# A change to a kernel

A Trainium2 kernel in raw Bass. Each change is traced through the code before it is run; then its result is given, and at the end why.

## The inputs

From the reference program:

~~~python
kernel_name = 'mk_gnn_preln_d4_gnn_r16_098c9e'
~~~

The reference program's inputs, by name, type and shape:

~~~text
x: float32 [3125, 256]
src: int32 [103125]
dst: int32 [103125]
edge_weight: float32 [103125]
L0_gnn_W1: float32 [256, 256]
L0_gnn_W2: float32 [256, 256]
L0_gnn_b: float32 [256]
L1_gnn_W: float32 [256, 256]
L1_gnn_b: float32 [256]
L1_gnn_W1: float32 [256, 256]
L1_gnn_b1: float32 [256]
L1_gnn_W2: float32 [256, 256]
L1_gnn_b2: float32 [256]
L2_gnn_W0: float32 [256, 256]
L2_gnn_b0: float32 [256]
L2_gnn_W1: float32 [256, 256]
L2_gnn_b1: float32 [256]
L2_gnn_gamma: float32 [256]
L2_gnn_beta: float32 [256]
L3_gnn_W: float32 [256, 256]
L3_gnn_attn_l: float32 [4, 64]
L3_gnn_attn_r: float32 [4, 64]
~~~

## The kernel

This version passes the check below. Parts that the changes do not touch are left out, as marked.

~~~python
import concourse.bass as bass
from concourse import mybir
import math
from contextlib import ExitStack
F32 = mybir.dt.float32
I32 = mybir.dt.int32
BF16 = mybir.dt.bfloat16
ALU = mybir.AluOpType
ACT = mybir.ActivationFunctionType
AX = mybir.AxisListType
P = 128
N = 3125
D = 256
NT = -(-N // P)
NP = NT * P
E = 103125
EC = -(-E // P)
# ... lines 18 to 21 left out
G = 26
# ... lines 23 to 25 left out
QB = -(-EC // P)
# ... lines 27 to 36 left out
def skewed(eng, n, main, late=None, begun=False):
    late = late or (lambda k, s, r: None)
    if not begun:
        main(0, 0, 0)
    with eng.Fori(0, (n - 1) // 2) as i:
        main(2 * i + 1, 1, i)
        late(2 * i, 0, i)
        main(2 * i + 2, 0, i + 1)
        late(2 * i + 1, 1, i)
    if n % 2 == 0:
        main(n - 1, 1, n // 2 - 1)
        late(n - 2, 0, n // 2 - 1)
# ... lines 49 to 61 stand in the diff
    def do(self, ins):
        self.n += 1
        ins.then_inc(self.sem, 1)
    def after(self):
        self.eng.wait_ge(self.sem, self.rounds + self.n)
# ... lines 67 to 76 left out
def build(nc, x_in, src, dst, ew, iota, dstg, vecs, cols, w0, w1, w2, w3, out):
    ctx = ExitStack()
    sems = {}
    def sem(name):
        if name not in sems:
            sems[name] = ctx.enter_context(nc.semaphore(name))
        return sems[name]
    with ctx:
        def sb(name, shape, dt=F32, c=ctx):
            return c.enter_context(nc.sbuf_tensor(name, shape, dt))
# ... lines 87 to 90 left out
        psum = ctx.enter_context(nc.psum_tensor("psum", [P, 8, 512], F32))
        xs = sb("xs", [P, NT, D])
        hx = sb("hx", [P, NT, D + 1])
        ident = sb("ident", [P, P])
# ... lines 95 to 113 left out
        shared.vecs, shared.cols, shared.w0 = vecs, cols, w0
# ... lines 115 to 117 left out
        shared.psum, shared.xs = psum, xs
        shared.hx, shared.ident, shared.rso = hx, ident, rso
# ... lines 120 to 124 left out
            shared.acc = sb("acc", [P, NT, D], F32, both)
# ... lines 126 to 131 left out
def phase_edges_and_l0(nc, sem, sb, a):
    psum, xs, hx, ident, rso, dinv = a.psum, a.xs, a.hx, a.ident, a.rso, a.dinv
# ... lines 134 to 136 left out
    acc, wz, wo, bz = a.acc, a.wz, a.wo, a.bz
    ctx = ExitStack()
    with ctx:
# ... lines 140 to 152 left out
        tk = buf("tk", [P, 2, NT, P, 2])
        zero = tk[:, 1, :, :, :].rearrange("p j d c -> p (j d c)")
        region = buf("region", [P, 3, NP])
        cs = region[:, 0, :].rearrange("p (j d) -> p j d", j=NT)
        ct = region[:, 1, :].rearrange("p (j s) -> p j s", j=NT)
        wt = region[:, 2, :].rearrange("p (j s) -> p j s", j=NT)
        srci, dsti, dst1, dst64, dst512, key, fl, sent, red = pieces(
            region[:, :, :].rearrange("p a n -> p (a n)"), (I32, EC), (I32, EC), (I32, EC), (I32, EC), (I32, EC),
            (F32, EC), (F32, 3, EC), (F32, EC), (F32, 3, P))
        t0, t1, f0 = fl[:, 0, :].bitcast(I32), fl[:, 1, :].bitcast(I32), fl[:, 2, :]
# ... lines 163 to 165 left out
        io2, hlo, lob, hib = pieces(hx[:, :, :].rearrange("p t d -> p (t d)"), (BF16, P, G), (BF16, 2, P, G),
                                    (BF16, EC), (BF16, EC))
        wl1, hhi, wsp, dstg = pieces(tk[:, 0, :, :, :].rearrange("p j d c -> p (j d c)"), (F32, 4, D),
                                     (BF16, 2, 4, NT * G), (BF16, 3, EC), (I32, GS * P // 4))
        hhi = hhi.rearrange("p s a (n c) -> p s a n c", n=NT)
# ... lines 171 to 176 left out
        identb = buf("identb", [P, P], BF16)
        zbb = buf("zbb", [P, 512], BF16)
# ... lines 179 to 183 left out
        needf, need = buf("needf", [1, NT]), buf("need", [1, NT], I32)
        clr = buf("clr", [1, NGS], I32)
        gm = buf("gm", [P, NT])
        wl0 = buf("wl0", [P, 4, D])
        hk = buf("hk", [P, D])
        q = buf("q", [P, D])
        ab = buf("ab", [P, 2, D])
        abT = buf("abT", [P, 4, P])
        e1 = buf("e1", [P, D])
        e2 = buf("e2", [P, D])
        sq = buf("sq", [P, D])
# ... lines 195 to 198 left out
        g1 = buf("g1", [P, D])
        st1, mv1 = buf("st1", [P, 6]), buf("mv1", [P, 2])
# ... lines 201 to 212 stand in the diff
        def blocks_of(eng):
            eng.wait_ge(sem("shift"), 1)
# ... lines 215 to 217 left out
        def _(eng):
# ... lines 219 to 228 left out
            eng.dma_start(xs[:, 0:NT - 1, :], a.x_in[0:(NT - 1) * P, :].rearrange("(t p) d -> p t d", p=P)).then_inc(sem("ldx"), 16)
            eng.dma_start(xs[0:N - (NT - 1) * P, NT - 1, :], a.x_in[(NT - 1) * P:N, :]).then_inc(sem("ldx"), 16)
            eng.dma_start(wl0[:, :, :], a.w0.rearrange("(c p) o -> p c o", p=P)).then_inc(sem("ld3"), 16)
            eng.dma_start(wl1, a.w1[0:2 * D, :].rearrange("(c p) o -> p c o", p=P)).then_inc(sem("ld3"), 16)
            eng.dma_start(wo[:, :, :], a.w1[2 * D:3 * D, :].rearrange("(c p) o -> p c o", p=P)).then_inc(sem("ld3"), 16)
            eng.dma_start(col[:, :], a.cols).then_inc(sem("ld3"), 16)
# ... lines 235 to 237 left out
            def clear(k, s, r):
# ... lines 239 to 241 left out
                eng.dma_start(tz[bass.ds(k, 1), :, :].rearrange("a p c -> (a p) c"), zero).then_inc(sem(f"ztab{s}"), 16)
            skewed(eng, NT, clear)
            eng.wait_ge(sem("ztab0"), 16 * (NT - NT // 2))
            eng.sem_inc(sem("cleared"), 1)
# ... lines 246 to 252 stand in the diff
                    n = eng.value_load(need[0:1, bass.ds(k, 1)], min_val=1, max_val=NGS)
                eng.wait_ge(sem("done"), n)
                eng.sem_inc(sem("pass"), 1)
                src_ap = tz[bass.ds(k, 1), :, :].rearrange("a p c -> (a p) c")
# ... lines 257 to 265 stand in the diff
                eng.wait_ge(sem(n), 16 * NT)
        @block.gpsimd
        def _(eng):
            n = [0]
            def do(ins):
                n[0] += 1
                ins.then_inc(sem("pool"), 1)
# ... lines 273 to 278 left out
            eng.memset(xs[:, NT - 1, :], 0.0).then_inc(sem("zero"), 1)
# ... lines 280 to 282 left out
            eng.tensor_copy(identb[:, :], ident[:, :]).then_inc(sem("const"), 1)
# ... lines 284 to 286 left out
            for g in range(NGS):
                if GS * g % P == 0:
                    eng.wait_ge(sem("cols"), GS * g // P + 1)
                tiles = eng.value_load(clr[0:1, g:g + 1], min_val=1, max_val=NT)
                eng.wait_ge(sem("cleared"), tiles)
                eng.sem_inc(sem("pass"), 1)
# ... lines 293 to 299 left out
        @block.vector
        def _(eng):
# ... lines 302 to 318 stand in the diff
            do(eng.tensor_copy(hib, t0))
            after()
            eng.wait_ge(sem("ldr"), 48)
            do(eng.tensor_tensor(fl[:, 0, :], dsti, dst1, ALU.is_gt))
            do(eng.tensor_tensor(fl[:, 1, :], dsti, dst64, ALU.is_equal))
            do(eng.tensor_tensor(fl[:, 2, :], dsti, dst512, ALU.is_equal))
# ... lines 325 to 344 left out
            def dedupe(c):
# ... lines 346 to 355 left out
                def weigh(m, b):
                    eng.wait_ge(sem("eq"), 8 * (c * blocks + b) + m + 1)
                    eng.wait_ge(sem("wf"), 8 * (c * blocks + b) + m + 1)
                    eng.tensor_tensor(many(wF[:, m % 2, :]), many(eq[:, m % 2, 0, :]),
                                      overlap(ewin[:, s, SB * m:SB * m + P]), ALU.mult).then_inc(sem("we"), 1)
                eng.wait_ge(sem(f"base{s}"), 32 * (c // 2) + 32)
                with eng.Fori(0, blocks) as b:
# ... lines 363 to 369 left out
                    eng.sem_inc(sem(f"free{s}"), 1)
# ... lines 371 to 380 left out
                eng.wait_ge(sem("turned"), c + 1)
# ... lines 382 to 386 left out
                eng.sem_inc(sem("cols"), 1)
# ... lines 388 to 399 left out
            do(eng.tensor_scalar(endi[:, :, :], endi[:, :, :], 7, None, ALU.logical_shift_right))
            after()
            do(eng.tensor_copy(ends[:, :, :], endi[:, :, :]))
            after()
# ... lines 404 to 409 stand in the diff
            do(eng.tensor_tensor(within[:, 1, :, :], tile_k, group_g(ends[:, 1, :]), ALU.is_ge))
            after()
            do(eng.tensor_tensor(within[:, 0, :, :], within[:, 0, :, :], within[:, 1, :, :], ALU.mult))
            after()
            do(eng.tensor_tensor(within[:, 0, :, :], within[:, 0, :, :], group_g(io[0:1, 1:NGS + 1]), ALU.mult))
# ... lines 415 to 419 left out
            eng.sem_inc(sem("need"), 1)
# ... lines 421 to 429 left out
            def onehot(g, s, r):
                cols = lambda t: t[:, bass.ds(G * g, G)].unsqueeze(1)
                if not (isinstance(g, int) and g == 0):
                    eng.wait_ge(sem("hfree"), g)
                eng.tensor_tensor(hlo[:, s, :, :], cols(lob).to_broadcast([P, P, G]), io2, ALU.is_equal).then_inc(sem("hot"), 1)
                do(eng.tensor_tensor(hhi[:, s, 0, :, :], cols(hib).to_broadcast([P, NT, G]), io2[:, 0:NT, :], ALU.is_equal))
                after()
                for n in range(3):
# ... lines 438 to 445 stand in the diff
            eng.wait_ge(sem("deg"), 1)
            php = ph.rearrange("p (a n) -> p a n", a=4)
            do(eng.tensor_scalar(od2[:, 0, :], php[:, 0, :], 1.0, None, ALU.max))
            do(eng.tensor_scalar(od3[:, 1, :], php[:, 1, :], 1.0, None, ALU.add))
# ... lines 450 to 466 left out
            do(eng.tensor_tensor(od3[:, 1, :], shift[:, :], rso[:, :], ALU.mult))
            do(eng.memset(hx[:, :, D:D + 1], 1.0))
            after()
            eng.sem_inc(sem("scaled"), 1)
            eng.wait_ge(sem("fold"), 1)
            do(eng.tensor_copy(wz[:, :, :].rearrange("p c o -> p (c o)"), pwz))
# ... lines 473 to 479 stand in the diff
            eng.sem_inc(sem("ab"), 2)
# ... lines 481 to 499 stand in the diff
                    do(eng.tensor_scalar(msk[:, :], pq[:, D:D + 1], 0.0, None, ALU.is_gt))
                    after()
                    eng.wait_ge(sem("hk"), k + 1)
                    do(eng.tensor_tensor(ab[:, 0, :], q[:, :], hk[:, :], ALU.add))
# ... lines 504 to 522 stand in the diff
                    do(eng.scalar_tensor_tensor(out=e2[:, :], in0=e1[:, :], scalar=0.01, in1=e1[:, :], op0=ALU.mult, op1=ALU.max))
# ... lines 524 to 530 stand in the diff
                    do(eng.reciprocal(nrm[:, 3:4], nrm[:, 2:3]))
                    after()
                    do(eng.scalar_tensor_tensor(out=row(xs, k), in0=e2[:, :], scalar=nrm[:, 3:4], in1=row(xs, k),
                                                op0=ALU.mult, op1=ALU.add))
                    after()
                    eng.sem_inc(sem("pass"), 1)
                    do(eng.bn_stats(st1[:, :], row(xs, k)))
                    after()
                    eng.sem_inc(sem("pass"), 1)
# ... lines 540 to 547 stand in the diff
                    do(eng.tensor_tensor(ln1[:, 2:3], ln1[:, 1:2], one(dinv), ALU.mult))
                    after()
                    do(eng.scalar_tensor_tensor(out=ln1[:, 3:4], in0=mv1[:, 0:1], scalar=-1.0, in1=ln1[:, 2:3],
                                                op0=ALU.mult, op1=ALU.mult))
# ... lines 552 to 560 stand in the diff
            eng.wait_ge(sem("pool"), 4)
            for d in (keyflat[0:EP], keyflat[KF + EP:KF + 2 * EP]):
                eng.dma_start(kf(d), sent).then_inc(sem("flat"), 16)
            for d, w in ((keyflat[EP:KF], 1), (keyflat[KF + 2 * EP:KF + 2 * EP + TAIL * EC], TAIL)):
                eng.dma_start(d.rearrange("(p c) -> p c", p=w), sent[0:w, :]).then_inc(sem("flat"), 16)
            eng.wait_ge(sem("key"), 1)
            eng.dma_start(kf(keyflat[KF:KF + EP]), key).then_inc(sem("flat"), 16)
            eng.wait_ge(sem("flat"), 80)
            blocks = blocks_of(eng)
            def windows(c):
                s, e = c % 2, c * P * P
                cut = lambda t, off: t[off:off + P * P].rearrange("(p e) -> p e", e=P)
                def window(t, off):
                    base = t[bass.ds(off, P)]
                    return bass.AP(tensor=base.tensor, offset=base.offset, ap=[[P, P], [1, P + SH - 1]])
                if c > 1:
                    eng.wait_ge(sem("cols"), c - 1)
                eng.dma_start(kb[:, s, :], cut(keyflat, KF + e)).then_inc(sem(f"base{s}"), 16)
                eng.dma_start(ewb[:, s, :], cut(a.ew, e)).then_inc(sem(f"base{s}"), 16)
                with eng.Fori(0, blocks) as b:
                    eng.wait_ge(sem(f"free{s}"), (c // 2) * blocks + b + 1)
                    for to, t, off in ((win[:, s, 0, :], keyflat, SH * b + (KF + e + 1)),
                                       (win[:, s, 1, :], keyflat, (KF + e - SH) - SH * b),
# ... lines 584 to 589 stand in the diff
            eng.activation(od3[:, 0, :], od2[:, 0, :], ACT.Sqrt).then_inc(sem("stat_r"), 1)
# ... lines 591 to 598 stand in the diff
                   .then_inc(sem("u"), 1)
# ... lines 600 to 637 stand in the diff
            eng.wait_ge(sem("const"), 1)
            eng.wait_ge(sem("run"), 1)
            eng.transpose(pg[0:1, 0:P], st[:, 5:6], ident[:, :]).then_inc(sem("run_t"), 1)
            eng.wait_ge(sem("run"), 2)
            for i in range(2):
                last = eng.transpose(pg[0:1, 4 * NGS * i:4 * NGS * (i + 1)], gmm[:, i:i + 1], ident[0:4 * NGS, 0:4 * NGS])
            last.then_inc(sem("run_t"), 1)
            blocks = blocks_of(eng)
            def dedupe(c):
                def zeros(st, sp):
                    return [mm(t, identb[:, :], zbb[:, :], st, sp) for t in (pF, pB, pW)]
                def same(m, b):
                    eng.wait_ge(sem("eq"), 8 * (c * blocks + b) + m + 1)
                    for f, p in ((0, pF), (1, pB)):
                        for h in range(SB * P // 512):
                            last = mm(p, identb[:, :], eq[:, m % 2, f, 512 * h:512 * h + 512], False, False)
                    last.then_inc(sem("ef"), 1)
                def weights(m, b):
                    eng.wait_ge(sem("we"), 8 * (c * blocks + b) + m + 3)
                    for h in range(SB * P // 512):
                        last = mm(pW, ident[:, :], wF[:, m % 2, 512 * h:512 * h + 512], False, False)
                    last.then_inc(sem("wf"), 1)
                first = zeros(True, False)
                if c == 0:
                    first[1].then_inc(sem("ef"), 2)
                    first[2].then_inc(sem("wf"), 2)
                with eng.Fori(0, blocks) as b:
                    same(0, b)
                    for m in range(1, SH // SB):
                        same(m, b)
                        weights(m - 1, b)
                    weights(SH // SB - 1, b)
                zeros(False, True)[2].then_inc(sem("sums"), 1)
                eng.wait_ge(sem("red"), c + 1)
                for i in range(3):
# ... lines 673 to 689 stand in the diff
                    mm(pwz[:, m * D:(m + 1) * D], wl1[:, c, m * P:(m + 1) * P], wl1[:, 2 + c, :], c == 0, c == 1)
            for m in range(2):
# ... lines 692 to 739 stand in the diff
    with ExitStack() as ctx:
        s_ = lambda n: sem("l1_" + n)
        gT = sb("gT", [P, 2, 2, 4 * P], F32, ctx)
        hT = sb("hT", [P, 2, 2, 4 * P], F32, ctx)
        pT = [psum[:, 2 * u:2 * u + 2, :] for u in range(2)]
        pZ, pD = psum[:, 4:6, :], psum[:, 6:8, :]
# ... lines 746 to 750 left out
        def _(eng):
            def turn(n):
                eng.wait_ge(s_("y"), n + 1)
                if n > 1:
                    eng.wait_ge(s_("gTa"), n - 1)
                    eng.wait_ge(s_("gTv"), n - 1)
                for c in range(2):
                    for i, t in enumerate(tiles(n)):
                        last = eng.transpose(pT[n % 2][:, c, i * P:(i + 1) * P], acc[:, t, c * P:(c + 1) * P], ident[:, :])
                last.then_inc(s_("T"), 1)
# ... lines 761 to 791 left out
        def _(eng):
            def take(n):
                eng.wait_ge(s_("T"), n + 1)
                if n > 1:
                    eng.wait_ge(s_("Z"), n - 1)
                eng.activation(gT[:, n % 2, 0, 0:width(n)], pT[n % 2][:, 0, 0:width(n)], ACT.Copy).then_inc(s_("gTa"), 1)
            take(0)
            for n in range(NB):
# ... lines 800 to 804 left out
                eng.activation(hT[:, n % 2, 0, 0:width(n)], pZ[:, 0, 0:width(n)], ACT.Relu, bias=bz[:, 0:1]).then_inc(s_("hTa"), 1)
        @block.vector
        def _(eng):
# ... lines 808 to 812 left out
            def take(n):
                eng.wait_ge(s_("T"), n + 1)
                if n > 1:
                    eng.wait_ge(s_("Z"), n - 1)
                eng.tensor_copy(gT[:, n % 2, 1, 0:width(n)], pT[n % 2][:, 1, 0:width(n)]).then_inc(s_("gTv"), 1)
            def add(n):
                for i, t in enumerate(tiles(n)[::2]):
                    two = slice(t, min(NT, t + 2))
                    eng.wait_ge(s_("D"), t // 2 + 1)
                    eng.tensor_tensor(xs[:, two, :].rearrange("p t d -> p (t d)"), xs[:, two, :].rearrange("p t d -> p (t d)"),
                                      pD[:, i, 0:(two.stop - t) * D], ALU.add).then_inc(s_("x"), 1)
# ... lines 824 to 843 left out
def phase_l2(nc, sem, sb, a, f):
    psum, xs, hx, ident = a.psum, a.xs, a.hx, a.ident
    flat2 = lambda t: t.rearrange("p a d -> p (a d)")
    with ExitStack() as ctx:
# ... lines 848 to 876 left out
        def _(eng):
            eng.dma_start(w[:, :, :], a.w2.rearrange("(c p) o -> p c o", p=P)).then_inc(s_("par"), 16)
            eng.dma_start(b1[:, :], a.vecs[3:4, :].to_broadcast([P, D])).then_inc(s_("par"), 16)
            eng.dma_start(col[:, :], a.cols).then_inc(s_("par"), 16)
# ... lines 881 to 894 left out
        def _(eng):
            eng.wait_ge(s_("edge"), 1)
            eng.partition_all_reduce(f.edges[:, :], f.edge[:, :], P, bass.bass_isa.ReduceOp.max).then_inc(s_("edges"), 1)
        @block.scalar
        def _(eng):
# ... lines 900 to 902 left out
            for t in range(NT):
                eng.activation(hx[:, t, 0:D], xs[:, t, :], ACT.Relu, bias=sh[:, t:t + 1], scale=rs[:, t:t + 1]).then_inc(s_("h"), 1)
# ... lines 905 to 914 left out
            def relu(g):
                part = slice(4 * g * P, 4 * g * P + real(g))
                for o in range(2):
                    eng.activation(yT[:, o, part], yT[:, o, part], ACT.Relu, bias=B[:, o:o + 1], scale=A[:, o:o + 1]).then_inc(s_("r"), 1)
            def feats(t):
                eng.wait_ge(s_("F"), t + 1)
                eng.activation(f.ftx[:, t, :, 0:HD], pF[:, t % 2, 0:D].rearrange("p (h d) -> p h d", h=H), ACT.Copy)
                eng.activation(f.sc[:, t, :], pF[:, t % 2, D:D + 2 * H], ACT.Copy).then_inc(s_("sc"), 1)
            def deviation(g):
                eng.wait_ge(s_("v"), g + 1)
                part = slice(4 * g, 4 * g + len(tiles(g)))
                eng.activation(sd[:, part], a.mv[:, part, 1], ACT.Sqrt, bias=a.eps[:, :]).then_inc(s_("sd"), 1)
# ... lines 927 to 929 left out
            for g in range(NQ):
                eng.wait_ge(s_("ln"), g + 2)
                for t in tiles(g):
                    eng.activation(hx[:, t, 0:D], xs[:, t, :], ACT.Relu, bias=sh[:, t:t + 1], scale=rs[:, t:t + 1]).then_inc(s_("h"), 1)
# ... lines 934 to 942 left out
        def _(eng):
            mm = lambda o, l, r_, st, sp: eng.matmul(o, l, r_, start=st, stop=sp, skip_group_check=True)
            def turn(t):
                eng.wait_ge(s_("h"), t + 1)
                if t > 1:
                    eng.wait_ge(s_("hT"), t - 1)
                for c in range(2):
                    last = eng.transpose(pA[:, t % 2, c * P:(c + 1) * P], hx[:, t, c * P:(c + 1) * P], ident[:, :])
                last.then_inc(s_("T"), 1)
# ... lines 952 to 964 left out
            for n in range(NQ * JC):
                g, j0 = n // JC, JC * (n % JC)
                cols = real(g)
# ... lines 968 to 1019 left out
        def _(eng):
# ... lines 1021 to 1032 left out
            def add(n):
# ... lines 1034 to 1036 left out
                eng.tensor_tensor(both[0], both[0], both[1], ALU.add).then_inc(s_("sum"), 1)
            def take(t):
                eng.wait_ge(s_("Z"), t + 1)
                eng.tensor_tensor(hx[:, t, 0:D], pz[:, t % 2, :], b1[:, :], ALU.add).then_inc(s_("z"), 1)
# ... lines 1041 to 1083 left out
            def accept(g, i):
# ... lines 1085 to 1088 left out
                eng.tensor_tensor(xt, xt, pX[g % 2][0:r, i, 0:n * D], ALU.add).then_inc(s_("x"), 1)
# ... lines 1090 to 1150 left out
RANGES = [(0, 7), (7, 6), (13, 6), (19, 6)]
# ... lines 1152 to 1162 left out
def to_rows(eng, src, ident, dst_ps, ready, took):
    for g in range(7):
# ... lines 1165 to 1167 left out
        last.then_inc(ready, 1)
def take_rows(eng, dst_sb, src_ps, ready, took):
    eng.sem_inc(took, 2)
    for g in range(7):
        w = min(4, NT - 4 * g) * P
        eng.wait_ge(ready, g + 1)
# ... lines 1174 to 1196 left out
    def sem(name):
        if name not in sems:
            sems[name] = ctx.enter_context(nc.semaphore(name))
        return sems[name]
    return sem
def l3_fast(nc, sem, sb, a, f, out):
    psum, xs, hx, ident = a.psum, a.xs, a.hx, a.ident
# ... lines 1204 to 1206 left out
    with ExitStack() as ctx:
# ... lines 1208 to 1221 left out
        acc = [[psum[:, 4 * b + 2 * u:4 * b + 2 * u + 2, :] for u in range(2)] for b in range(2)]
# ... lines 1223 to 1231 left out
        def _(eng):
            def store(r):
                eng.wait_ge(s_("x"), r + 1)
                t0, t1 = RANGES[r][0], min(NT - 1, RANGES[r][0] + RANGES[r][1])
                eng.dma_start(out[t0 * P:t1 * P, :].rearrange("(t p) d -> p t d", p=P), xs[:, t0:t1, :]).then_inc(s_("out"), 16)
                if r == len(RANGES) - 1:
                    eng.dma_start(out[(NT - 1) * P:N, :], xs[0:N - (NT - 1) * P, NT - 1, :]).then_inc(s_("out"), 16)
            for p, (i, r) in enumerate(PASSES):
                t0, nt = RANGES[r]
# ... lines 1241 to 1260 left out
        def _(eng):
# ... lines 1262 to 1266 left out
        def _(eng):
# ... lines 1268 to 1272 left out
            for u in range(2):
                eng.wait_ge(s_("wide"), u + 1)
                eng.activation(rb[:, u, 0:nt * P], acc[1][u].rearrange("p b n -> p (b n)")[:, 0:nt * P], ACT.Copy).then_inc(s_("rbp"), 1)
            for g in range(7):
                w = min(4, NT - 4 * g) * P
                eng.wait_ge(s_("rowed"), g + 1)
                eng.activation(rsb[:, 4 * g * P:4 * g * P + w], pR[0:H, g % 2, 0:w], ACT.Copy).then_inc(s_("rows"), 1)
# ... lines 1280 to 1291 left out
        def _(eng):
# ... lines 1293 to 1299 left out
            def divide(p):
                i, r = PASSES[p]
                t0, nt = RANGES[r]
# ... lines 1303 to 1326 left out
            def finish(r):
                nt = RANGES[r][1]
                eng.wait_ge(s_("elu"), r + 1)
                eng.scalar_tensor_tensor(out=xs[:, span(r), :], in0=neg[:, 0:nt, :], scalar=-1.0, in1=xs[:, span(r), :],
                                         op0=ALU.add, op1=ALU.add).then_inc(s_("x"), 1)
            for p, (i, r) in enumerate(PASSES):
                t0, nt = RANGES[r]
# ... lines 1334 to 1355 left out
        def _(eng):
# ... lines 1357 to 1362 left out
            def row(g):
                if g < 2:
                    eng.wait_ge(s_("rbp"), 2)
                else:
                    eng.wait_ge(s_("rows"), g - 1)
                for t in range(4 * g, min(NT, 4 * g + 4)):
                    last = eng.transpose(pR[0:H, g % 2, (t - 4 * g) * P:(t - 4 * g + 1) * P], rr[:, t, H:2 * H], ident[:, :])
                last.then_inc(s_("rowed"), 1)
            def turn(p):
                r = PASSES[p][1]
                t0, nt = RANGES[r]
                eng.wait_ge(s_("oT"), 2 * p + 2)
                for u in range(2):
                    for t in range(nt):
                        q = min(P, N - (t0 + t) * P)
                        last = eng.transpose(acc[p % 2][u][0:q, 0, t * FW:(t + 1) * FW], oT[0:FW, u, t * P:t * P + q], ident[0:FW, 0:FW])
                last.then_inc(s_("turned"), 1)
# ... lines 1380 to 1399 left out
def l3_tail(nc, sem, sb, a, out):
    xs, o = a.xs, a.hx[:, :, 0:D]
    s_ = lambda n: sem("l3t_" + n)
    with ExitStack() as ctx:
# ... lines 1404 to 1407 left out
        def _(eng):
# ... lines 1409 to 1422 left out
        def _(eng):
# ... lines 1424 to 1427 left out
        def _(eng):
# ... lines 1429 to 1434 left out
def l3_general(nc, sem, sb, a, ftx, sc, sc02, rr):
    psum, hx, ident = a.psum, a.hx, a.ident
# ... lines 1437 to 1440 left out
    with ExitStack() as ctx:
# ... lines 1442 to 1454 left out
        def _(eng):
# ... lines 1456 to 1470 left out
        def _(eng):
# ... lines 1472 to 1475 left out
                eng.sem_inc(s_("pass"), 1)
# ... lines 1477 to 1480 left out
        def _(eng):
# ... lines 1482 to 1488 left out
                eng.sem_inc(s_("pass"), 1)
# ... lines 1490 to 1493 left out
                    eng.sem_inc(s_("pass"), 1)
# ... lines 1495 to 1515 left out
        def _(eng):
# ... lines 1517 to 1519 left out
    with ExitStack() as ctx:
# ... lines 1521 to 1529 left out
        acc = [psum[:, 4 * u:4 * u + 4, :] for u in range(2)]
# ... lines 1531 to 1533 left out
        def _(eng):
# ... lines 1535 to 1548 left out
        def _(eng):
            def head(h, u, i):
                def step(cur, prev):
                    if cur:
                        k, s, half = cur
                        eng.wait_ge(s_(f"rb{u}"), 32 * i + 32)
                        eng.wait_ge(s_("mm"), NT * h + k + (4 if isinstance(k, int) else 1))
                        eng.activation(t4[:, s, :], rb[:, u, 0, :], ACT.Identity,
                                       bias=flat2(sc[:, bass.ds(k, 1), bass.ds(h, 1)])).then_inc(s_("t1"), 1)
                    if prev:
                        k, s, half = prev
                        eng.wait_ge(s_("mx"), NT * h + k + 1)
                        eng.activation(t4[:, s, :], t4[:, s, :], ACT.Exp).then_inc(s_("ex"), 1)
# ... lines 1562 to 1564 left out
        def _(eng):
            eng.sem_inc(s_("ev"), 2)
            eng.sem_inc(s_("pm"), 2)
            def head(h, u, i):
                def step(cur, prev):
                    if cur:
                        k, s, half = cur
                        eng.wait_ge(s_("t1"), NT * h + k + 1)
                        eng.scalar_tensor_tensor(out=t4[:, s, :], in0=rb[:, u, 1, :],
                                                 scalar=flat2(sc02[:, bass.ds(k, 1), bass.ds(h, 1)]),
                                                 in1=t4[:, s, :], op0=ALU.add, op1=ALU.max).then_inc(s_("mx"), 1)
                    if prev:
                        k, s, half = prev
                        eng.wait_ge(s_("ex"), NT * h + k + 1)
                        loads = (NT - NT // 2, NT // 2)[s % 2]
                        eng.wait_ge(s_(f"cj{s % 2}"), 16 * (loads * h + half + 1))
                        eng.scalar_tensor_tensor(out=t4[:, s, :], in0=t4[:, s, :], scalar=1.0,
                                                 in1=cj[:, s % 2, :, :].rearrange("p k d -> p (k d)"),
                                                 op0=ALU.min, op1=ALU.mult).then_inc(s_("pm"), 1)
# ... lines 1584 to 1601 left out
        def _(eng):
            eng.sem_inc(s_("mm"), 4)
            def head(h, u, i):
                def step(cur, prev):
                    if cur:
                        k, s, half = cur
                        if isinstance(k, int):
                            eng.wait_ge(s_("ev"), h + 1)
                        eng.wait_ge(s_("pm"), NT * h + k + 3)
                        for d in range(NT):
                            last = eng.matmul(at_(u, d), t4[:, s, d * P:(d + 1) * P],
                                              ftx[:, bass.ds(k, 1), bass.ds(h, 1), :].rearrange("p a h d -> p (a h d)"),
                                              start=isinstance(k, int) and d % PB == 0, stop=True, skip_group_check=True)
                        last.then_inc(s_("mm"), 1)
# ... lines 1616 to 1643 left out
~~~

## The check

Each version is built for the chip and then run in the instruction-level simulator with its race detector on. The run must end, and the outputs must be finite and agree with the reference within bounds. A version can fail by a data race, a semaphore race, a deadlock, NaN or inf, wrong values, a read of memory that it has not written, or a refusal by the build. The simulator fills memory that was never written with NaN and refuses most reads of bytes that still belong to an earlier tile.

## Change 1, to the kernel above

~~~diff
--- before.py
+++ after.py
@@ -49,13 +49,16 @@
         late(n - 1, 1, n // 2 - 1)
     else:
         late(n - 1, 0, n // 2)
-def overlapped(eng, n, step):
-    assert n % 2
+def overlapped(eng, step):
+    assert NT % 2
+    m = NT // 2
     step((0, 0, 0), None)
-    with eng.Fori(0, (n - 1) // 2) as i:
-        step((2 * i + 1, 1, i), (2 * i, 0, i))
-        step((2 * i + 2, 0, i + 1), (2 * i + 1, 1, i))
-    step(None, (n - 1, 0, n // 2))
+    with eng.Fori(0, m - 1) as i:
+        step((2 * i + 1, 1, i), (2 * i, 0))
+        step((2 * i + 2, 0, i + 1), (2 * i + 1, 1))
+    step((NT - 2, 1, m - 1), (NT - 3, 0))
+    step((NT - 1, 0, m), (NT - 2, 1), last=True)
+    step(None, (NT - 1, 0))
 class Chain:
     def __init__(self, eng, sem):
         self.eng, self.sem, self.n, self.rounds = eng, sem, 0, 0
@@ -201,12 +204,11 @@
         ln1 = buf("ln1", [P, 4])
         pF, pB, pW = psum[:, 0, :], psum[:, 1, :], psum[:, 2, :]
         pt = psum[:, 3, 0:3 * P].rearrange("p (n e) -> p n e", n=3)
-        phr = psum[0:4 * NT, 6, 0:P]
-        ph = psum[:, 7, 0:4 * NT]
+        ph = psum[:, 6, 0:4 * NT]
         pg = psum[:, 7, :]
         pq = psum[:, 0, 0:D + 1]
         pab, pe = psum[:, 1, :], psum[:, 1, 0:D]
-        ptc, ptw = psum[:, 2:4, :], psum[:, 4:6, :]
+        pC = psum[:, 2:6, :]
         pL = psum[:, 6:8, :]
         pwz, pbz = psum[:, 4, :], psum[:, 5, 0:2]
         columns = lambda c: min(P, EC - c * P)
@@ -246,7 +248,8 @@
             eng.wait_ge(sem("need"), 1)
             def load(k, s, r):
                 eng.wait_ge(sem("tv"), 7 * k + 7)
-                eng.wait_ge(sem("ta"), 7 * k + 7)
+                eng.wait_ge(sem("ct"), k + 1)
+                eng.wait_ge(sem("wt"), k + 1)
                 if isinstance(k, int):
                     n = eng.value_load(need[0:1, k:k + 1], min_val=1, max_val=NGS)
                 else:
@@ -257,9 +260,9 @@
                 eng.dma_start(tk[:, s, :, :, :].rearrange("p j d c -> p (j d c)"), src_ap).then_inc(sem(f"tk{s}"), 16)
             def store(k, s, r):
                 one = lambda t: t[bass.ds(k, 1), :, :, :].rearrange("a p j d -> (a p) j d")
-                eng.wait_ge(sem("cs"), k + 1)
+                eng.wait_ge(sem("tv"), 14 + 7 * k + 7)
                 eng.dma_start(one(counts), cs).then_inc(sem("cs_out"), 16)
-                eng.wait_ge(sem("tv"), 14 + 7 * k + 7)
+                eng.wait_ge(sem("ct"), k + 3)
                 eng.dma_start(counts_t[:, :, bass.ds(k, 1), :].rearrange("j p k s -> p (j k) s"), ct).then_inc(sem("ct_out"), 16)
             skewed(eng, NT, load, store)
             for n in ("cs_out", "ct_out"):
@@ -302,17 +305,9 @@
             ch = Chain(eng, sem("dve"))
             do, after = ch.do, ch.after
             eng.wait_ge(sem("ld"), 32)
-            do(eng.tensor_scalar(t0, dsti, 7, None, ALU.logical_shift_right))
-            do(eng.tensor_scalar(t1, dsti, 127, None, ALU.bitwise_and))
-            after()
-            do(eng.scalar_tensor_tensor(out=f0, in0=t0, scalar=float(P * NP), in1=t1, op0=ALU.mult, op1=ALU.add))
-            after()
+            do(eng.scalar_tensor_tensor(out=key, in0=dsti, scalar=float(NP), in1=srci, op0=ALU.mult, op1=ALU.add))
             do(eng.tensor_scalar(t0, srci, 7, None, ALU.logical_shift_right))
             do(eng.tensor_scalar(t1, srci, 127, None, ALU.bitwise_and))
-            after()
-            do(eng.scalar_tensor_tensor(out=f0, in0=t0, scalar=float(P), in1=f0, op0=ALU.mult, op1=ALU.add))
-            after()
-            do(eng.scalar_tensor_tensor(out=key, in0=t1, scalar=float(NP), in1=f0, op0=ALU.mult, op1=ALU.add))
             after()
             eng.sem_inc(sem("key"), 1)
             do(eng.tensor_copy(lob, t1))
@@ -404,6 +399,7 @@
             do(eng.tensor_scalar(clr[:, :], ends[:, 0, :], 1.0, None, ALU.add))
             after()
             dedupe(0)
+            dedupe(1)
             tile_k = io[0:1, 0:NT].unsqueeze(2).to_broadcast([1, NT, NGS])
             group_g = lambda t: t.unsqueeze(1).to_broadcast([1, NT, NGS])
             do(eng.tensor_tensor(within[:, 0, :, :], group_g(ends[:, 0, :]), tile_k, ALU.is_ge))
@@ -438,8 +434,6 @@
                     eng.tensor_tensor(hhi[:, s, 1 + n, :, :], hhi[:, s, 0, :, :], cols(wsp[:, n, :]).to_broadcast([P, NT, G]),
                                       ALU.mult).then_inc(sem("hot"), 1)
             ch.run(NG, 1, onehot)
-            eng.wait_ge(sem("degr"), 1)
-            eng.tensor_copy(sq[0:4 * NT, 0:P], phr).then_inc(sem("degc"), 1)
             eng.wait_ge(sem("ldx"), 32)
             a.layernorm_stats(ch)
             a.aggregate_stats(ch)
@@ -473,7 +467,7 @@
             do(eng.tensor_tensor(bz[:, :], pbz, col[:, 2:4], ALU.add))
             after()
             eng.sem_inc(sem("tv"), 14)
-            for c in range(1, QB):
+            for c in range(2, QB):
                 dedupe(c)
             do(eng.memset(acc[:, :, :], 0.0))
             after()
@@ -481,19 +475,29 @@
             eng.sem_inc(sem("af"), 2)
             ch2 = Chain(eng, sem("dve2"))
             begun = ch.n
-            def step(cur, prev):
+            def take(k, g):
+                w = min(4, NT - 4 * g)
+                eng.wait_ge(sem("tc"), 7 * k + g + 1)
+                if g == 0 and not (isinstance(k, int) and k == 0):
+                    eng.wait_ge(sem("cs_out"), 16 * k)
+                eng.tensor_copy(cs[:, 4 * g:4 * g + w, :].rearrange("p j d -> p (j d)"), pC[:, g % 4, 0:w * P]).then_inc(sem("tv"), 1)
+            def step(cur, prev, last=False):
                 row = lambda t, k: t[:, bass.ds(k, 1), :].rearrange("p a d -> p (a d)")
+                def lift(n):
+                    j, z = prev
+                    w = min(2, NT - 2 * n)
+                    part = acc[:, 2 * n:2 * n + w, :].rearrange("p j d -> p (j d)")
+                    eng.wait_ge(sem("ag"), 13 * j + n + 1)
+                    eng.tensor_tensor(part, part, pL[:, (n + z) % 2, 0:w * D], ALU.add).then_inc(sem("af"), 1)
+                def fill(g):
+                    if last:
+                        lift(6 + g)
+                    else:
+                        take(k + 1, g)
                 if cur:
                     k, s, r = cur
                     ch.n, ch.rounds = begun, 13 * k
                     one = lambda t: t[:, bass.ds(k, 1)]
-                    def take(g):
-                        w = min(4, NT - 4 * g)
-                        eng.wait_ge(sem("tc"), 7 * k + g + 1)
-                        if g == 0 and not (isinstance(k, int)):
-                            eng.wait_ge(sem("ct_out"), 16 * k)
-                        eng.tensor_copy(ct[:, 4 * g:4 * g + w, :].rearrange("p j s -> p (j s)"),
-                                        ptc[:, (g + s) % 2, 0:w * P]).then_inc(sem("tv"), 1)
                     eng.wait_ge(sem("q"), k + 1)
                     eng.wait_ge(sem("abfree"), k + 1)
                     do(eng.tensor_scalar(q[:, :], pq[:, 0:D], one(rso), None, ALU.mult))
@@ -504,19 +508,16 @@
                     after()
                     eng.tensor_tensor(ab[:, 1, :], q[:, :], hk[:, :], ALU.mult).then_inc(sem("ab"), 1)
                 if prev:
-                    j, z, _ = prev
+                    j, z = prev
                     ch2.n, ch2.rounds = 0, 2 * j
                     eng.wait_ge(sem("g1"), j + 1)
                     ch2.do(eng.tensor_tensor(row(xs, j), row(xs, j), bc[:, 1, :], ALU.add))
                     ch2.do(eng.tensor_tensor(row(acc, j), row(acc, j), g1[:, :], ALU.add))
                     ch2.after()
-                    for n in range(13):
-                        w = min(2, NT - 2 * n)
-                        part = acc[:, 2 * n:2 * n + w, :].rearrange("p j d -> p (j d)")
-                        eng.wait_ge(sem("ag"), 13 * j + n + 1)
-                        eng.tensor_tensor(part, part, pL[:, (n + z) % 2, 0:w * D], ALU.add).then_inc(sem("af"), 1)
+                    for n in range(6 if last else 13):
+                        lift(n)
                 if cur:
-                    take(0)
+                    fill(0)
                     eng.wait_ge(sem("e"), k + 1)
                     do(eng.scalar_tensor_tensor(out=e1[:, :], in0=pe, scalar=msk[:, :], in1=bc[:, 0, :], op0=ALU.mult, op1=ALU.add))
                     after()
@@ -524,7 +525,7 @@
                     after()
                     eng.tensor_tensor_reduce(out=sq[:, :], in0=e2[:, :], in1=e2[:, :], scale=1.0, scalar=0.0,
                                              op0=ALU.mult, op1=ALU.add, accum_out=nrm[:, 0:1]).then_inc(sem("ss"), 1)
-                    take(1)
+                    fill(1)
                     eng.wait_ge(sem("root"), k + 1)
                     do(eng.tensor_scalar(nrm[:, 2:3], nrm[:, 1:2], 1e-12, None, ALU.max))
                     after()
@@ -540,8 +541,8 @@
                     do(eng.bn_aggr(mv1[:, :], st1[:, :]))
                     after()
                     eng.sem_inc(sem("var1"), 1)
-                    take(2)
-                    take(3)
+                    fill(2)
+                    fill(3)
                     eng.wait_ge(sem("sd1"), k + 1)
                     do(eng.reciprocal(ln1[:, 1:2], ln1[:, 0:1]))
                     after()
@@ -552,9 +553,11 @@
                     after()
                     eng.sem_inc(sem("ln1"), 1)
                     for g in range(4, 7):
-                        take(g)
+                        fill(g)
                     assert ch.n == begun + 13, ch.n - begun
-            overlapped(eng, NT, step)
+            for g in range(7):
+                take(0, g)
+            overlapped(eng, step)
         @block.scalar
         def _(eng):
             kf = lambda t: t.rearrange("(p c) -> p c", p=P)
@@ -584,6 +587,7 @@
                                        (ewin[:, s, :], a.ew, SH * b + (e + 1))):
                         eng.dma_start(to[:, 0:P + SH - 1], window(t, off)).then_inc(sem(f"win{s}"), 16)
             windows(0)
+            windows(1)
             eng.wait_ge(sem("ldm"), 48)
             eng.activation(io2, io[:, :].unsqueeze(2).to_broadcast([P, P, G]), ACT.Copy).then_inc(sem("io2"), 1)
             eng.wait_ge(sem("stat"), 1)
@@ -591,8 +595,8 @@
             eng.activation(shift[:, :], mv[:, :, 1], ACT.Sqrt, bias=eps[:, :]).then_inc(sem("stat_r"), 1)
             eng.wait_ge(sem("stat_r"), 2)
             eng.activation(od2[:, 0, :], od2[:, 1, :], ACT.Sqrt).then_inc(sem("stat_r"), 1)
-            eng.sem_inc(sem("ta"), 14)
-            windows(1)
+            eng.sem_inc(sem("ct"), 2)
+            eng.sem_inc(sem("wt"), 2)
             eng.wait_ge(sem("scaled"), 1)
             for t in range(NT):
                 eng.activation(hx[:, t, 0:D], xs[:, t, :], ACT.Relu, bias=od3[:, 1, t:t + 1], scale=od3[:, 0, t:t + 1])\
@@ -600,38 +604,33 @@
             for c in range(2, QB):
                 windows(c)
             eng.sem_inc(sem("abfree"), 1)
-            def tile(k, s, r):
+            def step(cur, prev, last=False):
+                if not cur:
+                    return
+                k, s, r = cur
                 one = lambda t: t[:, bass.ds(k, 1)]
-                eng.wait_ge(sem(f"tk{s}"), 16 * r + 16)
-                if not isinstance(k, int):
-                    eng.wait_ge(sem("cs_out"), 16 * k)
-                eng.activation(cs, tk[:, s, :, :, 0], ACT.Copy).then_inc(sem("cs"), 1)
                 eng.wait_ge(sem("ab"), k + 2)
                 eng.activation(hk[:, :], xs[:, bass.ds(k, 1), :].rearrange("p a d -> p (a d)"), ACT.Relu,
                                bias=one(shift), scale=one(rstd)).then_inc(sem("hk"), 1)
-                def take(g):
-                    w = min(4, NT - 4 * g)
-                    eng.wait_ge(sem("tw"), 7 * k + g + 1)
-                    eng.activation(wt[:, 4 * g:4 * g + w, :].rearrange("p j s -> p (j s)"),
-                                   ptw[:, (g + s) % 2, 0:w * P], ACT.Copy).then_inc(sem("ta"), 1)
+                eng.wait_ge(sem(f"tk{s}"), 16 * r + 16)
+                if prev:
+                    eng.wait_ge(sem("ct_out"), 16 * k)
+                eng.activation(ct, tk[:, s, :, :, 0], ACT.Copy).then_inc(sem("ct"), 1)
                 eng.wait_ge(sem("abt"), k + 1)
                 eng.activation(abT[:, :, :].rearrange("p c n -> p (c n)"), pab, ACT.Copy).then_inc(sem("abfree"), 1)
-                take(0)
-                take(1)
+                if not last:
+                    if prev:
+                        eng.wait_ge(sem("ag"), 13 * k)
+                    eng.activation(wt, tk[:, s, :, :, 1], ACT.Copy).then_inc(sem("wt"), 1)
                 eng.wait_ge(sem("ss"), k + 1)
                 eng.activation(nrm[:, 1:2], nrm[:, 0:1], ACT.Sqrt).then_inc(sem("root"), 1)
-                take(2)
-                take(3)
                 eng.wait_ge(sem("var1"), k + 1)
                 eng.activation(ln1[:, 0:1], mv1[:, 1:2], ACT.Sqrt, bias=eps[:, :]).then_inc(sem("sd1"), 1)
-                take(4)
-                take(5)
                 eng.wait_ge(sem("ln1"), k + 1)
                 eng.sem_inc(sem("pass"), 1)
                 eng.activation(g1[:, :], xs[:, bass.ds(k, 1), :].rearrange("p a d -> p (a d)"), ACT.Relu,
                                bias=ln1[:, 3:4], scale=ln1[:, 2:3]).then_inc(sem("g1"), 1)
-                take(6)
-            skewed(eng, NT, tile)
+            overlapped(eng, step)
         @block.tensor
         def _(eng):
             mm = lambda o, l, r_, st, sp: eng.matmul(o, l, r_, start=st, stop=sp, skip_group_check=True)
@@ -673,17 +672,15 @@
                     last = eng.transpose(pt[:, i, :], red[:, i, :], ident[:, :])
                 last.then_inc(sem("turned"), 1)
             dedupe(0)
-            mm(phr, identb[:, 0:4 * NT], zbb[:, 0:P], True, False).then_inc(sem("hfree"), 1)
+            dedupe(1)
+            mm(ph, identb[:, :], zbb[:, 0:4 * NT], True, False).then_inc(sem("hfree"), 1)
             def degrees(g, s, r):
                 eng.wait_ge(sem("hot"), 4 * g + 4)
                 for c in range(G):
-                    last = mm(phr, hhi[:, s, :, :, c].rearrange("p a n -> p (a n)"), hlo[:, s, :, c], False, False)
+                    last = mm(ph, hlo[:, s, :, c], hhi[:, s, :, :, c].rearrange("p a n -> p (a n)"), False, False)
                 last.then_inc(sem("hfree"), 1)
             skewed(eng, NG, degrees)
-            mm(phr, identb[:, 0:4 * NT], zbb[:, 0:P], False, True).then_inc(sem("degr"), 1)
-            eng.wait_ge(sem("degc"), 1)
-            eng.wait_ge(sem("need"), 1)
-            eng.transpose(ph, sq[0:4 * NT, 0:P], ident[0:4 * NT, 0:4 * NT]).then_inc(sem("deg"), 1)
+            mm(ph, identb[:, :], zbb[:, 0:4 * NT], False, True).then_inc(sem("deg"), 1)
             eng.wait_ge(sem("ld3"), 96)
             for m in range(2):
                 for c in range(2):
@@ -692,48 +689,70 @@
                 for c in range(2):
                     last = mm(pbz[:, m:m + 1], wl1[:, 2 + c, m * P:(m + 1) * P], col[:, c:c + 1], c == 0, c == 1)
             last.then_inc(sem("fold"), 1)
-            for c in range(1, QB):
+            for c in range(2, QB):
                 dedupe(c)
-            def step(cur, prev):
+            def turn(k, s, g):
+                if g > 3:
+                    eng.wait_ge(sem("tv"), 14 + 7 * k + g - 3)
+                for j in range(4 * g, min(NT, 4 * g + 4)):
+                    o = (j - 4 * g) * P
+                    last = eng.transpose(pC[:, g % 4, o:o + P], tk[:, s, j, :, 0], ident[:, :])
+                last.then_inc(sem("tc"), 1)
+            def step(cur, prev, last=False):
                 if cur:
                     k, s, r = cur
-                    eng.wait_ge(sem(f"tk{s}"), 16 * r + 16)
                     eng.wait_ge(sem("ab"), k + 1)
                     for j in range(NT):
-                        if isinstance(k, int):
+                        if not prev:
                             eng.wait_ge(sem("u"), j + 1)
-                        last = eng.matmul(pq, tk[:, s, j, :, 0], hx[:, j, :], start=j == 0, stop=j == NT - 1)
-                    last.then_inc(sem("q"), 1)
-                if prev:
-                    j, z, _ = prev
-                    eng.wait_ge(sem("g1"), j + 1)
-                    eng.wait_ge(sem("ta"), 7 * j + 21)
-                    for n in range(13):
+                        if j % 4 == 0:
+                            eng.wait_ge(sem("tv"), 14 + 7 * k + j // 4 + 1)
+                        mul = eng.matmul(pq, cs[:, j, :], hx[:, j, :], start=j == 0, stop=j == NT - 1)
+                    mul.then_inc(sem("q"), 1)
+                def gathered(chunks):
+                    j, z = prev
+                    of = wt if cur or j != NT - 1 else tk[:, 0, :, :, 1]
+                    for n in chunks:
                         eng.wait_ge(sem("af"), 13 * j + n + 1)
                         for t in range(2 * n, min(NT, 2 * n + 2)):
-                            last = eng.matmul(pL[:, (n + z) % 2, (t % 2) * D:(t % 2 + 1) * D], wt[:, t, :], g1[:, :],
-                                              start=True, stop=True, skip_group_check=True)
-                        last.then_inc(sem("ag"), 1)
-                if cur:
-                    def turn(g):
-                        for c, bank, free, ready in ((0, ptc, "tv", "tc"), (1, ptw, "ta", "tw")):
-                            eng.wait_ge(sem(free), 7 * k + g + 13)
-                            for j in range(4 * g, min(NT, 4 * g + 4)):
-                                o = (j - 4 * g) * P
-                                last = eng.transpose(bank[:, (g + s) % 2, o:o + P], tk[:, s, j, :, c], ident[:, :])
-                            last.then_inc(sem(ready), 1)
+                            mul = eng.matmul(pL[:, (n + z) % 2, (t % 2) * D:(t % 2 + 1) * D], of[:, t, :], g1[:, :],
+                                             start=True, stop=True, skip_group_check=True)
+                        mul.then_inc(sem("ag"), 1)
+                def turn_ab():
                     eng.wait_ge(sem("ab"), k + 3)
                     for c in range(4):
-                        last = eng.transpose(pab[:, c * P:(c + 1) * P], ab[:, c // 2, (c % 2) * P:(c % 2 + 1) * P], ident[:, :])
-                    last.then_inc(sem("abt"), 1)
-                    turn(0)
+                        mul = eng.transpose(pab[:, c * P:(c + 1) * P], ab[:, c // 2, (c % 2) * P:(c % 2 + 1) * P], ident[:, :])
+                    mul.then_inc(sem("abt"), 1)
+                def dense():
                     eng.wait_ge(sem("abfree"), k + 2)
                     for c in range(4):
-                        last = eng.matmul(pe, abT[:, c, :], wl0[:, c, :], start=c == 0, stop=c == 3)
-                    last.then_inc(sem("e"), 1)
+                        mul = eng.matmul(pe, abT[:, c, :], wl0[:, c, :], start=c == 0, stop=c == 3)
+                    mul.then_inc(sem("e"), 1)
+                if prev:
+                    eng.wait_ge(sem("g1"), prev[0] + 1)
+                    if cur:
+                        eng.wait_ge(sem("wt"), prev[0] + 3)
+                if last:
+                    gathered(range(0, 4))
+                    turn_ab()
+                    gathered(range(4, 6))
+                    dense()
+                    gathered(range(6, 13))
+                elif not cur:
+                    gathered(range(13))
+                else:
+                    if prev:
+                        gathered(range(13))
+                    turn_ab()
+                    eng.wait_ge(sem(f"tk{1 - s}"), 16 * (r + s) + 16)
+                    turn(k + 1, 1 - s, 0)
+                    dense()
                     for g in range(1, 7):
-                        turn(g)
-            overlapped(eng, NT, step)
+                        turn(k + 1, 1 - s, g)
+            eng.wait_ge(sem("tk0"), 16)
+            for g in range(7):
+                turn(0, 0, g)
+            overlapped(eng, step)
 def phase_l1(nc, sem, sb, a):
     psum, xs, ident, dinv = a.psum, a.xs, a.ident, a.dinv
     acc, wz, wo, bz = a.acc, a.wz, a.wo, a.bz
~~~

### Trace

1. The hunks, in order.
- `overlapped` loses `n` and peels its last two trips; `last=True` is passed once.
- `phr` goes; `ph` moves to bank 6; `ptc`, `ptw` (banks 2:4, 4:6) become `pC` (banks 2 to 5).
- `load` and `store` (sync) wait on `ct`, `wt`, `tv` in place of `ta`, `cs`.
- `key` becomes `dst*NP + src`.
- `dedupe(1)` and `windows(1)` move up on vector, tensor and scalar.
- `degr`, `degc` and the `sq` copy go; degree operands swap.
- Vector now fills `cs` from `pC`; scalar copies `ct` and `wt` straight from `tk`.
- Tensor: `pq` reads `cs`; `turn(k+1)` runs inside step k; a prologue turns tile 0 before the loop.

2. Key. For the real edges the largest value is 3124*3200+3124 = 9,999,924, below 2^24, so fp32 holds it exactly. The table row becomes dst tile, partition dst&127, column src. `tk[:, s, j, :, 0]` is then [dst, src], so direct copies give the former `ct` and `wt`, and transposing gives `cs` as [src, dst]. `pq` with `cs[:, j, :]` stationary contracts over src, and the gather with `wt` contracts over dst. Layout agrees.

3. Degrees. Stationary `hlo[:, s, :, c]` is 128 columns and moving `hhi` is 4*25 = 100 columns, so the output is [128, 100], which fits `ph`. It is the transpose of the former `phr`, and this is what `php` expects. The `need` wait is dropped; `ph` is now bank 6, so bank 7 is not touched here. The opening zero matmul has start set and the rest accumulate. Closed.

4. Moved `dedupe(1)`. Does vector reach it before scalar can feed it? Scalar issues `windows(0)`, `windows(1)` with no wait between except `free1`, whose first count vector posts before `dedupe(0)`; `dedupe(1)` supplies the later ones. Tensor calls `dedupe(1)` right after `dedupe(0)`. No printed vector line before it needs `io2` or `stat_r`. The three engines keep the same order. Closed on the printed lines.

5. `load(k)` overwrites slot k%2, last used by tile k-2. Turns of k-2 are taken when `tv` = 14+7(k-2)+7 = 7k+7; the `ct` copy is done at 2+(k-2)+1 = k+1, and `wt` likewise. All three match the waits. Tile 24 skips the `wt` copy, and the gather reads `tk[:, 0, :, :, 1]`; 24 is even and no load follows. Closed.

6. `store`. `cs` for k is complete at `tv` 14+7k+7, and `ct` at k+3; both waits match. Vector's first take of k waits `cs_out` 16*k; scalar's `ct` waits `ct_out` 16*k. Closed.

7. `pC` in the steady state. `turn(k+1, ..., g)` for g of 0 to 3 has no wait of its own. Does it overwrite a bank not yet taken? Step k's `pq` loop on the same engine waits `tv` up to 14+7k+7, that is all seven takes of k, before those turns. For g of 4, the wait is 14+7(k+1)+1, the take of g=0 of tile k+1 in the same bank. Closed.

8. Gather counters. `af` starts with the `sem_inc` of 2, and chunk n of tile j waits 13j+n+1, so each use of the two `pL` banks waits for the lift two chunks back. In the last step, vector lifts 6 chunks, then `fill(g)` does 6 to 12: 13 in all. Tensor issues chunks 0-3, `turn_ab`, 4-5, `dense`, 6-12. Vector writes `ab` before lifting, so `turn_ab` can go. `wt` overwrite waits `ag` 13*k, all gathers of k-1. No cycle.

9. The prologue on tensor: `eng.wait_ge(sem("tk0"), 16)` and then `turn(0, 0, g)`. It writes banks 2, 3, 4, 5 for g of 0 to 3 with no `tv` wait. Who used these banks last? `pwz` and `pbz` (4, 5) are read by vector before `sem_inc(sem("tv"), 14)`, which `load(0)` needs (`tv` 7), so those two are ordered. Bank 2 is `pW`; tensor's own `wait_ge(sem("red"), c + 1)` comes after vector has reduced it.

10. Bank 3 is `pt`. Tensor's last act in `dedupe(6)` (QB = ceil(806/128) = 7) is `last = eng.transpose(pt[:, i, :], red[:, i, :], ident[:, :])` and `then_inc(sem("turned"), 1)`. Vector then does `wait_ge(sem("turned"), c + 1)` and consumes the turned sums before `sem_inc(sem("cols"), 1)`; its exact lines are left out, but these sums have no other use. Tensor meanwhile passes straight to `tk0`. Does `tk0` imply that vector has finished?

11. `tk0` follows `load(0)`, which needs `need`, `tv` 7, `ct` 1, `wt` 1 and `done` of n = need[0]. Vector posts `tv` 14 before `for c in range(2, QB)`, so it says nothing about `dedupe(6)`. `done` counts scatter groups, and group g asks only `cols` of `GS * g // P + 1`. The build-up of `need` per tile and of `clr` per scatter group, and the `dsti` against `dst1` comparisons, fit edges ordered by dst; tile 0 has about 103125/25 = 4125 edges, well inside the first 16384 of `dedupe(0)`. Then n asks for `cols` 1, and `tk0` can reach 16 long before `dedupe(6)` ends. Only if one of the last three groups touches tile 0 would n drag in `cols` 7.

12. The former tensor `step` began with `wait_ge(sem("ab"), k + 1)` before any write, and `ab` is raised only after all of vector's dedupes. The new code still has that wait, but inside `step`, after the seven prologue turns. `turn(0, 0, 0)` fills bank 2, and `turn(0, 0, 1)` writes bank 3 while vector's read of `pt` for c = 6 is ordered by nothing. The `tv` wait for g of 4 comes too late. The Trainium skill's PSUM page says that a TensorE write and a VectorE read on one bank and quadrant at once is a collision, and that nothing arbitrates. The two also share bytes.

13. Weighing. Arithmetic, slots and counters close; the removed `ab` guard before the prologue's bank 3 write is not replaced on the printed lines. It is exposed for dst-ordered edges, and would be hidden only if need[0] reached into the last three groups. The forecast is a data race on PSUM bank 3 between `turn(0, 0, 1)` and vector's read of `pt`.

Verdict before the run: it fails with a data race (chance of passing: 27 in 100).

### Result

The version failed with a data race.

~~~text
PsumBankConflict: PSUM bank conflict (core 0): DVE READ(psum) and the earlier PE WRITE(psum) both use PSUM bank 3, partitions 0-31, and nothing orders them: the earlier instruction is PE instruction #1226 and engine DVE is only synchronized with PE instructions through #1218.
Prior Instruction I-5916 :  PE Matmult out=[dt.float32@psum_set+1920:[[4096, 128], [1, 128]]] in=[dt.float32@ident_set:[[128, 128], [1, 128]], dt.float32@tk_set+1792:[[12800, 128], [2, 128]]] start_tensor_calc=True stop_tensor_calc=True is_transpose=True tile_size=(128, 128) tile_position=(0, 0)  update:S[tc]++1
Current Instruction I-3988 : DVE TensorCopy wait:S[turned]>=7 out=[dt.int32@idxT_set+768:[[806, 128], [1, 38]]] in=[dt.float32@psum_set+1536:[[4096, 128], [1, 38]]]  update:S[dve]++1
  Fil
~~~

## Trying a fix

Step 12 found this: PE #1226 writes bank 3; DVE, known only through #1218, reads at `turned` 7. The prologue needs `ab` first. Two last-trip gaps also need waits: `g1` is rewritten before chunks 10-12 finish; row 24 of `acc` follows `lift(12)` unwaited.

~~~diff
--- before.py
+++ after.py
@@ -512,4 +512,6 @@
                     ch2.n, ch2.rounds = 0, 2 * j
                     eng.wait_ge(sem("g1"), j + 1)
+                    if not cur:
+                        eng.wait_ge(sem("af"), 13 * j + 2)
                     ch2.do(eng.tensor_tensor(row(xs, j), row(xs, j), bc[:, 1, :], ALU.add))
                     ch2.do(eng.tensor_tensor(row(acc, j), row(acc, j), g1[:, :], ALU.add))
@@ -628,4 +630,6 @@
                 eng.activation(ln1[:, 0:1], mv1[:, 1:2], ACT.Sqrt, bias=eps[:, :]).then_inc(sem("sd1"), 1)
                 eng.wait_ge(sem("ln1"), k + 1)
+                if last:
+                    eng.wait_ge(sem("ag"), 13 * k)
                 eng.sem_inc(sem("pass"), 1)
                 eng.activation(g1[:, :], xs[:, bass.ds(k, 1), :].rearrange("p a d -> p (a d)"), ACT.Relu,
@@ -750,4 +754,5 @@
                     for g in range(1, 7):
                         turn(k + 1, 1 - s, g)
+            eng.wait_ge(sem("ab"), 1)
             eng.wait_ge(sem("tk0"), 16)
             for g in range(7):
~~~

`ab` rises after every dedupe and its `after()`, before vector needs `tc`, so the prologue is ordered without a cycle. `ag` reaches 312 from tiles 0 to 23 without needing the last `g1`. `af` reaches 314 from the opening 2 and 24 times 13 lifts. These counts rest on printed lines. The remaining risk is another fault beyond the first message, in the reused `region` or in a left-out line. Chance of passing: 83 in 100.

The patched version passed the check.

The run confirms that the bank 3 order holds and the counts are reachable; it was not made on a chip. The `ab` wait cures the fault but adds more order than needed: the prologue's turns also stand behind `eng.memset(acc[:, :, :], 0.0)`, so that overlap is given up, where a wait for `cols` at 7 should be enough. That wait rests on the left-out lines of `dedupe` before `cols` is raised. The `ag` and `af` waits were not run alone, so neither is proven necessary.

## Why change 1 failed

The deciding rule is the Trainium skill's PSUM page: a TensorE write and a VectorE read on one bank and quadrant that nothing orders can collide, even at disjoint columns, with no arbitration. A chip can therefore raise the error or lose `pt`. Before the change, `ab`, raised after the dedupe loop, held every such write back.

The `g1` gap, which no message showed, has its own rule: a buffer that another engine reads may be rewritten only after a signal or a barrier that covers its last read.

The trace in hindsight. Steps 10 to 12 decided it. The result settles the doubt whether `need` for tile 0 might order the two: it does not. Step 11's edge order and `done` counts rested partly on left-out lines.

Step 13 is false in "slots and counters close". `g1` was never tested: in the last step vector posts `ln1` after `fill(3)`, which is lift 9, so scalar may write `g1` for tile 24 while the gathers of tile 23, chunks 10 to 12, still read it. No run shows this second fault alone; the patched version orders it with `ag` at 312. No step tested row 24 of `acc` either: `lift(12)` of tile 23 writes it, and in the last call vector adds `g1` to it with no wait on that lift. The patch orders the two with `af` at 314, and no run shows this gap alone. Step 1's "last two trips" is wrong: the loop goes from 12 trips to 11 and so loses one, which holds two steps.

To carry over. When a software-pipelined loop gains a prologue that writes PSUM before the loop's first wait, list the earlier accesses by other engines to each bank it fills, and find for each an order that covers it: a wait in the prologue, or one that the writing engine has already passed, as `red` does for bank 2. Also check a peeled last step for buffers whose reads have moved past the signal that frees them.
